# A change to a kernel

A Trainium2 kernel in Tile for eight cores. Each change is traced through the code before it is run; then its result is given, and at the end why.

## The inputs

From the reference program:

~~~python
kernel_name = 'mk_cond_seq_d2_seqx_r4_d69f15'
~~~

The reference program's inputs, by name, type and shape, before any split over the cores:

~~~text
x: bfloat16 [16, 256, 256]
cond_1024: bfloat16 [16, 256]
condB_cfgscale: bfloat16 [16]
L0_cond_norm_in_w: bfloat16 [256]
L0_cond_pre_w: bfloat16 [256, 256]
L0_cond_harm_w: bfloat16 [256, 16]
L0_cond_harm_b: bfloat16 [256]
L0_cond_style_w: bfloat16 [256, 256]
L0_cond_merge_w: bfloat16 [256, 512]
L0_cond_merge_b: bfloat16 [256]
L0_cond_ffn_w1: bfloat16 [1024, 256]
L0_cond_ffn_b1: bfloat16 [1024]
L0_cond_ffn_w2: bfloat16 [256, 1024]
L0_cond_ffn_b2: bfloat16 [256]
L0_cond_norm_out_w: bfloat16 [256]
L1_cond_W_ada: bfloat16 [256, 256]
L1_cond_b_ada: bfloat16 [256]
L1_cond_ln1_g: bfloat16 [256]
L1_cond_ln1_b: bfloat16 [256]
L1_cond_Wqkv: bfloat16 [3072, 256]
L1_cond_qn_g: bfloat16 [64]
L1_cond_qn_b: bfloat16 [64]
L1_cond_kn_g: bfloat16 [64]
L1_cond_kn_b: bfloat16 [64]
L1_cond_Wout: bfloat16 [256, 1024]
L1_cond_mlp_g: bfloat16 [256]
L1_cond_mlp_b: bfloat16 [256]
L1_cond_Wgate: bfloat16 [8, 256]
L1_cond_fc1s: bfloat16 [8, 1024, 256]
L1_cond_b1s: bfloat16 [8, 1024]
L1_cond_fc2s: bfloat16 [8, 256, 1024]
L1_cond_b2s: bfloat16 [8, 256]
~~~

## The kernel

This version passes the check below. Parts that the changes do not touch are left out, as marked.

~~~python
import numpy as np
import ml_dtypes
import concourse.bass as bass
from concourse import mybir
from concourse.libnrt import ArmIdentity, get_fabric
F32 = mybir.dt.float32
F16 = mybir.dt.float16
BF = mybir.dt.bfloat16
AF = mybir.ActivationFunctionType
OP = mybir.AluOpType
AX = mybir.AxisListType
ENG = mybir.EngineType
GROUPS = [list(range(8))]
CORES = ("core_a", "core_b", "hbm")
NPASS = 6
CAP = 96
NPC = 4
LAG = 8
RATE = 1
ND = 1
PACE = (1, 1, 1, 2, 2, 3)
def input_shard_spec():
    return {
        "x": (CORES, None, None),
        "cond_1024": (CORES, None),
        "condB_cfgscale": (CORES,),
        "L1_cond_fc1s": (CORES, None, None),
        "L1_cond_fc2s": (CORES, None, None),
        "L0_cond_ffn_w1": (CORES, None),
        "L0_cond_ffn_w2": (None, CORES),
        "L1_cond_Wout": (None, CORES),
    }
def _bf(a):
    return np.ascontiguousarray(a).astype(ml_dtypes.bfloat16)
def _consts():
    p = np.arange(128)
    ident = np.eye(128, dtype=np.float32)
    cent = np.eye(128, dtype=np.float32) - (p[:, None] // 64 == p[None, :] // 64) / 64.0
    T = 256
# ... lines 40 to 68 left out
    maskr = ((p % 16)[:, None] == np.arange(16)[None, :]).astype(np.float16)
    return _bf(cb1), _bf(cb2), _bf(selT.reshape(16, -1)), np.ascontiguousarray(cf), np.ascontiguousarray(maskr)
def kernel(tc, ins, outs):
    nc = tc.nc
    out = outs[0]
    PE, ACT, DVE, POOL, SP = nc.tensor, nc.scalar, nc.vector, nc.gpsimd, nc.sync
# ... lines 75 to 80 left out
    with tc.sbuf_pool(name="keep", bufs=1) as kp:
        def K(shape, dt, name):
            return kp.tile(shape, dt, name=name)
        CB1 = K([128, cb1_np.shape[1]], BF, "CB1")
        CB2 = K([128, cb2_np.shape[1]], BF, "CB2")
        CF = K([128, cf_np.shape[1]], F32, "CF")
        MR = K([128, 16], F16, "MR")
        b2all = K([8, 256], BF, "b2all")
        EXPO = K([128, 3], F32, "EXPO")
        E6, E5, ONE = EXPO[:, 0:1], EXPO[:, 1:2], EXPO[:, 2:3]
        VB = K([128, 24], F32, "VB")
        B1S = K([128, 64], F32, "B1S")
        tok = K([128, 4, 264], F32, "tok")
        gme = K([128, 8, 4], F32, "gme")
        gmx = K([128, 8, 4], F32, "gmx")
        gm = gme[:].rearrange("p e n -> p n e")
        WALL = K([128, 8, 4096], BF, "WALL")
        tokn = K([128, 4, 256], BF, "tokn")
        IDB, ONES, HST = CB1[:, 0:128], CB1[:, 640:768], CB1[0:16, 768:1024]
        FOLD = CB1[:, 128:640].rearrange("p (k t) -> p k t", k=2)
        CENT, TRI = CB2[:, 0:128], CB2[:, 128:256]
        SEL = CB2[:, 256:416]
        IOTAB = CB2[:, 416 : 416 + CAP]
        IDF, THR0, CPS, STEP = CF[:, 0:128], CF[:, 128:129], CF[:, 129 : 129 + NPASS], CF[:, 129 + NPASS : 129 + 2 * NPASS]
        SLOT = CF[0:CAP, 129 + 2 * NPASS : 130 + 2 * NPASS]
        B1, B2, BADA, LG, LB, MG, MLB = VB[:, 0:8], VB[:, 8:10], VB[:, 10:12], VB[:, 12:14], VB[:, 14:16], VB[:, 16:18], VB[:, 18:20]
        QB = VB[:, 20:21]
        fpool = tc.sbuf_pool(name="fr", bufs=1)
        fp = fpool.__enter__()
        fwork = tc.sbuf_pool(name="fw", bufs=2)
        wk = [fwork.__enter__()]
        front = tc.psum_pool(name="ps", bufs=1)
        ps = front.__enter__()
        share = {
            "aTa": "a", "q0": "a", "aTb": "b", "q1": "b", "LA": "c", "k0": "c", "LB": "d", "k1": "d",
# ... lines 116 to 118 left out
        def T(shape, dt, name):
            return fp.tile(shape, dt, name=name, tag=share.get(name, name))
        def W(shape, dt, tag, bufs=None):
            return wk[0].tile(shape, dt, name=tag, tag=tag, bufs=bufs)
        def A(shape=(128, 512), dt=F32):
            return ps.tile(list(shape), dt, name="A", tag="A", bufs=6)
# ... lines 125 to 135 left out
        SELT = SELTt[:].rearrange("p (t m) -> p t m", t=16)
        xt = T([128, 4, 256], BF, "xt")
        def vec(eng, tile_, row, key, n):
            eng.dma_start(out=tile_[row : row + n, :], in_=ins[key][:].rearrange("(c p) -> c p", p=128))
        def row(eng, dst, key):
            eng.dma_start(out=dst, in_=ins[key][:].rearrange("(o d) -> o d", o=1))
        def load_w(eng, name, key, ot, inn, pat="(t p) i -> p t i"):
            t = T([128, ot, inn], BF, name)
            eng.dma_start(out=t[:], in_=ins[key].rearrange(pat, p=128))
            return t
        TABLE = "natural_log_exp_and_others"
        ACT.preload_act_table_set(TABLE)
# ... lines 148 to 150 left out
        for _ in range(6):
            PE.matmul(pe_up[:], lhsT=sE[:, 0:128], rhs=sE[:], start=True, stop=True)
        for t_ in wrow + [b2row, SELTt]:
            DVE.memset(t_[:], 0.0)
# ... lines 155 to 200 left out
        def evac(dst, src, eng=None, scale=None, bias=None):
# ... lines 202 to 204 left out
            if eng == "v":
# ... lines 206 to 209 left out
                elif scale is None:
                    DVE.tensor_scalar(dst, src, bias, None, OP.add)
                else:
                    DVE.tensor_scalar(dst, src, scale, bias, OP.mult, OP.add)
            else:
                if scale is None and bias is None:
                    ACT.copy(dst, src)
                else:
                    ACT.activation(dst, src, AF.Identity, bias=0.0 if bias is None else bias, scale=1.0 if scale is None else scale)
        def transpose_rows(dst, src, ot, kc, scale=None, rhs=None, t0=0, eng=None):
            step = 8 if rhs is None else 4
            for c in range(kc):
                for g in range(0, ot, step):
                    n = min(step, ot - g)
                    pt = A([128, n, 128], BF if rhs is None else F32)
                    for i in range(n):
                        blk = src[:, t0 + g + i, c * 128 : (c + 1) * 128]
                        if rhs is None:
                            PE.transpose(pt[:, i, :], blk, IDB)
                        else:
                            PE.matmul(pt[:, i, :], lhsT=blk, rhs=rhs, start=True, stop=True)
                    evac(dst[:, c, g * 128 : (g + n) * 128], pt[:].rearrange("p n o -> p (n o)"), eng, scale=None if scale is None else scale(c))
                    yield
        def transpose_cols(dst, src, kc):
            for g in range(0, kc, 4):
                n = min(4, kc - g)
                pt = A([128, n, 256], BF)
                for i in range(n):
                    for o in range(2):
                        PE.transpose(pt[:, i, o * 128 : (o + 1) * 128], src[:, o, (g + i) * 128 : (g + i + 1) * 128], IDB)
                evac(dst[:, g : g + n, 0:256], pt[:])
                yield
        def rsqrt(dst, src, eps_, op=OP.add, tmp=None):
            tmp = dst if tmp is None else tmp
            if op == OP.max:
                DVE.tensor_scalar(tmp, src, eps_, None, op)
                ACT.activation(tmp, tmp, AF.Ln)
            else:
                ACT.activation(tmp, src, AF.Ln, bias=(E6 if eps_ == 1e-6 else E5)[0 : tmp.shape[0], :])
            ACT.activation(dst, tmp, AF.Exp, scale=-0.5)
        DVE.memset(EXPO[:, 0:1], 1e-6)
        DVE.memset(EXPO[:, 1:2], 1e-5)
        DVE.memset(EXPO[:, 2:3], 1.0)
        XR = T([128, 2, 264], BF, "XR")
        WGT = XR[:, :, 256:264]
        DVE.memset(XR[:], 0.0)
        VA = T([128, 10], F32, "VA")
        COND, NIW, HB, NOW = VA[:, 0:4], VA[:, 4:6], VA[:, 6:8], VA[:, 8:10]
# ... lines 258 to 263 left out
        SH1 = T([128, 8, 520], BF, "SH1")
        SH2 = T([128, 8, 1032], BF, "SH2")
        condT = T([128, 2, 2], BF, "condT")
        tgb = T([128, 2, 2], BF, "tgb")
# ... lines 268 to 271 left out
        FS = T([128, 4096], BF, "FS")
        def prep_gate():
            ph = A([16, 256], BF)
            for o in range(2):
                PE.transpose(ph[:, o * 128 : (o + 1) * 128], harm[:, o, :], IDB)
            hwT = T([16, 256], BF, "hwT")
            DVE.tensor_copy(hwT[:], ph[:])
# ... lines 279 to 282 left out
            for c in range(2):
                PE.matmul(pg[:, c, :], lhsT=hwT[:, c * 128 : (c + 1) * 128], rhs=HST, start=True, stop=True)
            yield from transpose_rows(preT, pre_n, 2, 2, scale=lambda c: NIW[:, c : c + 1], eng="v")
            for c in range(2):
# ... lines 287 to 292 left out
        def prep_dir():
            yield from transpose_rows(styT, sty_n, 2, 2, eng="v")
            ptg = A([128, 2, 2], F32)
            for m in range(2):
                for c in range(2):
                    PE.matmul(ptg[:, m, :], lhsT=styT[:, c, m * 128 : (m + 1) * 128], rhs=condT[:, c, :], start=(c == 0), stop=(c == 1))
            DVE.tensor_copy(tgb[:], ptg[:])
            ACT.activation(tsqb[:], ptg[:], AF.Square)
            ACT.activation(sg[:], condT[:], AF.Exp, scale=-1.0)
            prep_xr()
            yield
        def prep_target():
            pts = A([128, 2], F32)
            for c in range(2):
                PE.matmul(pts[:], lhsT=ONES, rhs=tsqb[:, c, :], start=(c == 0), stop=(c == 1))
            rsqrt(rnt[:], pts[:], 1e-24, OP.max, rnt[:])
            DVE.tensor_scalar(cfgh[:], cfgb[:], 2.0, -2.0, OP.min, OP.max)
            DVE.tensor_scalar(cfgh[:], cfgh[:], 0.5, None, OP.mult)
            DVE.tensor_scalar(omc[:], cfgh[:], -1.0, 1.0, OP.mult, OP.add)
            DVE.scalar_tensor_tensor(rnt[:], rnt[:], -1.0, cfgh[:], OP.mult, OP.mult)
            yield
        def prep_row():
            for b in range(2):
                pr = A([1, 256], F32)
                for c in range(2):
                    PE.matmul(pr[:], lhsT=tgb[:, c, b : b + 1], rhs=mrgT[:, 2 + c, :], start=(c == 0), stop=(c == 1))
                ACT.copy(wrow[b][0:1, :], pr[:])
            yield
        def prep_xr():
            pw = A([128, 2, 8], BF)
            for c in range(2):
                PE.transpose(pw[:, c, :], wg_n[:, c * 128 : (c + 1) * 128], IDB[0:8, 0:8])
            for c in range(2):
                DVE.tensor_copy(XR[:, c, c * 128 : (c + 1) * 128], IDB)
            DVE.tensor_copy(XR[:, :, 256:264], pw[:])
        def prep_share():
            p1 = A([128, 4, 128], BF)
            for c in range(2):
                PE.transpose(p1[:, c, :], w1p[:, c * 128 : (c + 1) * 128], IDB)
            for o in range(2):
                PE.transpose(p1[:, 2 + o, :], w2p[:, o, :], IDB)
            for c in range(2):
                ACT.activation(OWN1[:, c * 128 : (c + 1) * 128], p1[:, c, :], AF.Copy, scale=NOW[:, c : c + 1])
            ACT.copy(OWN1[:, 256:512], p1[:, 2:4, :].rearrange("p n o -> p (n o)"))
            pg = A([128, 8], F32)
            for c in range(2):
# ... lines 339 to 341 left out
        def prep_share2():
            pq = A([128, 4, 128], F32)
            for i in range(2):
                for c in range(2):
                    PE.matmul(pq[:, 2 * i + c, :], lhsT=qkvp[:, i, c * 128 : (c + 1) * 128], rhs=CENT, start=True, stop=True)
            evac(OWN2[:, 0:512], pq[:].rearrange("p n o -> p (n o)"), "s")
            p2 = A([128, 4, 128], BF)
            for c in range(2):
                PE.transpose(p2[:, c, :], qkvp[:, 2, c * 128 : (c + 1) * 128], IDB)
            for o in range(2):
                PE.transpose(p2[:, 2 + o, :], wop[:, o, :], IDB)
            ACT.copy(OWN2[:, 512:1024], p2[:].rearrange("p n o -> p (n o)"))
            po = A([128, 8], F32)
            for c in range(2):
                PE.matmul(po[:], lhsT=wop[:, c, :], rhs=WGT[:, c, :], start=(c == 0), stop=(c == 1))
            DVE.tensor_copy(OWN2[:, 1024:1032], po[:])
            with tc.collective(replica_groups=GROUPS, shared_outs=[SH1[:], SH2[:]], sems=2) as cc:
                i0 = cc.remote_dma_broadcast_einops(SH1[:], OWN1[:], remote_sem=cc.sems[0], repeat="R p f -> S p R f")
                i1 = cc.remote_dma_broadcast_einops(SH2[:], OWN2[:], remote_sem=cc.sems[1], repeat="R p f -> S p R f")
                cc.wait_inc(cc.sems[0], i0, acquire=[SH1[:]])
                cc.wait_inc(cc.sems[1], i1, acquire=[SH2[:]])
            yield
        def prep_ffn():
            pvb = A([128, 22], BF)
            PE.transpose(pvb[:], vpb[:], IDB[0:22, 0:22])
            DVE.tensor_copy(VB[:, 0:22], pvb[:])
            b2c = T([128, 2], BF, "b2c")
            DVE.tensor_copy(b2c[:], B2)
            pb2 = A([1, 8], F32)
            for c in range(2):
                PE.matmul(pb2[:], lhsT=b2c[:, c : c + 1], rhs=WGT[:, c, :], start=(c == 0), stop=(c == 1))
            DVE.tensor_copy(b2row[0:1, 256:264], pb2[:])
            yield
        def prep_shift():
            DVE.tensor_scalar(sg[:], sg[:], 1.0, None, OP.add)
            DVE.reciprocal(sg[:], sg[:])
            sil = T([128, 2, 2], BF, "sil")
# ... lines 379 to 385 left out
            lbb = T([128, 2], F32, "lbb")
            DVE.tensor_tensor(lbb[:], LB, BADA, OP.add)
            for m in range(2):
                DVE.tensor_scalar(sh[:, m, :], psh[:, m, :], lbb[:, m : m + 1], None, OP.add)
            yield
        def prep_gains():
            v_ = SELTt[0:16, 0:1024].rearrange("p (a d) -> p a d", d=64)
            for i in range(2):
                DVE.tensor_tensor(v_, v_, gains[:, i : i + 1, :].broadcast_to([16, 16, 64]), OP.mult)
            DVE.tensor_scalar(VB[:, 22:23], QB, VB[:, 21:22], 0.125, OP.mult, OP.mult)
            yield
        def prep_out():
            pvc = A([128, 64], BF)
            PE.transpose(pvc[:], vpc[:], IDB[0:64, 0:64])
            DVE.tensor_copy(B1S[:], pvc[:])
            yield
        def prep_fs(q):
            pt = A([128, 8, 128], BF)
            for i in range(8):
                if q < 2:
                    PE.transpose(pt[:, i, :], f1_n[:, i, q * 128 : (q + 1) * 128], IDB)
                else:
                    PE.transpose(pt[:, i, :], f2_n[:, i % 2, ((q - 2) * 4 + i // 2) * 128 : ((q - 2) * 4 + i // 2 + 1) * 128], IDB)
            yield
            DVE.tensor_copy(FS[:, q * 1024 : (q + 1) * 1024], pt[:].rearrange("p n o -> p (n o)"))
            yield
        def prep_expert():
            with tc.collective(replica_groups=GROUPS, shared_outs=[WALL[:]], sems=1) as cc:
                i0 = cc.remote_dma_broadcast_einops(WALL[:], FS[:], remote_sem=cc.sems[0], repeat="R p f -> S p R f")
                cc.wait_inc(cc.sems[0], i0, acquire=[WALL[:]])
        def background():
            pv = A([128, 10], BF)
            PE.transpose(pv[:], vpa[:], IDB[0:10, 0:10])
            DVE.tensor_copy(VA[:], pv[:])
            DVE.tensor_copy(condT[:].rearrange("p c b -> p b c"), COND.rearrange("p (b c) -> p b c", b=2))
# ... lines 421 to 450 left out
        def fill(n):
            for _ in range(n):
                done.add(next(bg, "end"))
        def need(name):
            while name not in done:
                fill(1)
        QA, QBB, QC, QD = (T([128, 2, 2, 512], BF, n) for n in ("LA", "LB", "LC", "LD"))
# ... lines 458 to 461 left out
        HB_ = (slice(0, 256), slice(256, 512))
        def lead():
# ... lines 464 to 474 left out
            for c in range(2):
                for j in range(4):
                    PE.transpose(px[:, c, j * 128 : (j + 1) * 128], xt[:, j, c * 128 : (c + 1) * 128], IDB)
            evac(xT[:], px[:], "v")
            for b in range(2):
# ... lines 480 to 483 left out
                evac(fT[:, :, HB_[b]], pf[:], "v" if b else "s")
                if not b:
                    fill(1)
            need("gate")
# ... lines 488 to 504 left out
            sc = W([128, 512], F32, "sc", 1)
            oms = W([128, 512], BF, "oms", 1)
            for b in range(2):
                DVE.tensor_scalar(rg[:, HB_[b]], pqs[:, HB_[b]], 1e-24, None, OP.max)
# ... lines 509 to 515 left out
            for b in range(2):
                h = HB_[b]
                DVE.scalar_tensor_tensor(sc[:, h], pd[:, h], rnt[:, b : b + 1], rg[:, h], OP.mult, OP.mult)
                DVE.tensor_scalar(oms[:, h], sc[:, h], omc[:, b : b + 1], None, OP.add)
                DVE.tensor_tensor(u[:, :, h], gT[:, :, h], oms[:, h].rearrange("p (o t) -> p o t", o=1).broadcast_to([128, 2, 256]), OP.mult)
            need("target")
            for b in range(2):
                DVE.tensor_scalar(sE[0:1, HB_[b]], sc[0:1, HB_[b]], -1.0, cfgh[0:1, b : b + 1], OP.mult, OP.add)
            for m in range(2):
                for c in range(2):
# ... lines 526 to 532 left out
            for m in range(2):
                PE.matmul(pr[:], lhsT=ONES, rhs=ysq[:, m, :], start=(m == 0), stop=(m == 1))
            ry = W([128, 512], BF, "oms", 1)
            ryf = W([128, 512], F32, "rg", 1)
            for b in range(2):
# ... lines 538 to 556 left out
        ZR = T([128, 2, 8, 2, 2, 1], F32, "ZR")
        redo = {}
        late = []
        def chain(b):
            x1, st, mv = (T([128, 2, w], F32, f"{n}{b}") for n, w in (("x1", 264), ("st", 6), ("mv", 2)))
            r1 = T([128, 2], F32, f"r1{b}")
            hn = T([128, 2, 256], BF, f"hn{b}")
            for n in range(2):
                pn = A([128, 264], F32)
                tt = slice(b * 256 + n * 128, b * 256 + (n + 1) * 128)
                PE.matmul(pn[:], lhsT=ONES, rhs=b2row[:], start=True, stop=False)
                for c in range(2):
                    PE.matmul(pn[:], lhsT=xT[:, c, tt], rhs=XR[:, c, :], start=False, stop=False)
# ... lines 570 to 574 left out
                DVE.bn_aggr(mv[:, n, :], st[:, n, :])
                evac(x1[:, n, :], pn[:], "s")
            rsqrt(r1[:], mv[:, :, 1], 1e-5)
            for n in range(2):
                DVE.tensor_scalar(hn[:, n, :], x1[:, n, 0:256], mv[:, n, 0:1], r1[:, n : n + 1], OP.subtract, OP.mult)
            yield 1
            hT = T([128, 2, 256], BF, f"hT{b}")
            phn = A([128, 2, 256], BF)
            for c in range(2):
                for n in range(2):
                    PE.transpose(phn[:, c, n * 128 : (n + 1) * 128], hn[:, n, c * 128 : (c + 1) * 128], IDB)
            for c in range(2):
                evac(hT[:, c, :], phn[:, c, :], "v", scale=LG[:, c : c + 1], bias=sh[:, c, b : b + 1])
            yield 1
            qh = T([128, 8, 256], BF, f"q{b}")
            kh = T([128, 8, 256], BF, f"k{b}")
            def qk(tp):
                return (qh if tp < 4 else kh)[:, 2 * (tp % 4) : 2 * (tp % 4) + 2, :]
            pvar = [None, None]
            sqs = []
            rB = [T([128, 256], BF, f"rB{i}{b}") for i in range(2)]
            def variance(tp):
                j = tp // 4
                if tp % 4 == 0:
                    pvar[j] = ps.tile([128, 256], F32, name="V", tag="V", bufs=2)
                for i in range(2):
                    t = 2 * (tp % 4) + i
                    PE.matmul(pvar[j][:], lhsT=SEL[:, 30 - 2 * t : 158 - 2 * t], rhs=sqs[tp][:, i, :], start=(t == 0), stop=(t == 7))
                if tp % 4 == 3:
                    rBf = W([128, 256], F32, "rBf", 1)
                    rsqrt(rB[j][:], pvar[j][:], 1e-5, tmp=rBf[:])
            def scale_pair(tp):
                pb = A([128, 2, 256])
                for i in range(2):
                    PE.matmul(pb[:, i, :], lhsT=SELT[:, 2 * tp + i, :], rhs=rB[tp // 4][:], start=True, stop=True)
                v_ = qk(tp)
                DVE.tensor_tensor(v_, pb[:], v_, OP.mult)
                if tp < 4:
                    DVE.tensor_scalar(v_, v_, VB[:, 22:23], None, OP.add)
            for tp in range(8):
                wo_ = 0 if tp < 4 else 256
                pq = A([128, 2, 256])
                for i in range(2):
                    m = (tp % 4) * 2 + i
                    for c in range(2):
                        PE.matmul(pq[:, i, :], lhsT=SH2[:, m, wo_ + c * 128 : wo_ + (c + 1) * 128], rhs=hT[:, c, :], start=(c == 0), stop=(c == 1))
                evac(qk(tp), pq[:], "s")
                sq = W([128, 2, 256], BF, "sq", 4)
# ... lines 623 to 631 left out
            variance(6)
            vS = T([128, 2, 16, 66], BF, f"vS{b}")
            POOL.memset(vS[:, :, :, 64:66], 1.0)
            for n in range(2):
                for hf in range(2):
                    pvv = A([128, 8, 64], F32)
                    for c in range(2):
                        PE.matmul(pvv[:].rearrange("p (r h) d -> p r (h d)", r=4), lhsT=hT[:, c, n * 128 : (n + 1) * 128], rhs=SH2[:, 4 * hf : 4 * hf + 4, 512 + c * 128 : 640 + c * 128], start=(c == 0), stop=(c == 1))
                    evac(vS[:, n, hf * 8 : (hf + 1) * 8, 0:64], pvv[:])
                    if not n:
                        if not hf:
                            variance(7)
                        else:
                            scale_pair(1)
                    else:
                        if not hf:
                            scale_pair(4)
                        else:
                            scale_pair(5)
                    yield 1
            oS = T([128, 2, 1024], BF, f"oS{b}")
            Ps = {}
            oT = T([128, 8, 256], BF, f"oT{b}")
            pw_ = []
            def flip_oT(t0):
                pt = A([128, 2, 256], BF)
                for t in range(2):
                    for n in range(2):
                        PE.transpose(pt[:, t, n * 128 : (n + 1) * 128], oS[:, n, (t0 + t) * 128 : (t0 + t + 1) * 128], IDB)
                evac(oT[:, t0 : t0 + 2, :], pt[:], "v" if t0 % 4 else "s")
            def project(t0):
                for n in range(2):
                    if t0 == 0:
                        pw_.append(A([128, 264], F32) if b else ps.tile([128, 264], F32, name="V", tag="V", bufs=2))
                    for t in range(t0, t0 + 2):
                        PE.matmul(pw_[n][:], lhsT=oT[:, t, n * 128 : (n + 1) * 128], rhs=SH2[:, t, 768:1032], start=(t == 0), stop=(t == 7))
            def attend(t):
                s = [A([128, 2, 256]) for _ in range(2)]
                for mt in range(2):
                    for hh in range(2):
                        PE.matmul(
                            s[hh][:, mt, :],
                            lhsT=kh[hh * 64 : hh * 64 + 64, t, mt * 128 : (mt + 1) * 128],
                            rhs=qh[hh * 64 : hh * 64 + 64, t, :],
                            start=True, stop=True,
                        )
                P = W([128, 2, 2, 256], BF, "P", 5)
                for hh in range(2):
                    ACT.activation(P[:, hh], s[hh][:], AF.Exp)
                Ps[t] = P
            def weigh(t):
                P = Ps[t]
                po = A([128, 2, 2, 66], F32)
                for nt in range(2):
                    for hh in range(2):
                        for mt in range(2):
                            PE.matmul(
                                po[:, nt, hh, :],
                                lhsT=P[:, hh, mt, nt * 128 : (nt + 1) * 128],
                                rhs=vS[:, mt, 2 * t + hh, :],
                                start=(mt == 0), stop=(mt == 1),
                            )
                rz = ZR[:, b, t]
                DVE.reciprocal(rz, po[:, :, :, 64:65])
                for nt in range(2):
                    DVE.tensor_tensor(
                        oS[:, nt, t * 128 : (t + 1) * 128].rearrange("p (h d) -> p h d", h=2),
                        po[:, nt, :, 0:64], rz[:, nt].broadcast_to([128, 2, 64]), OP.mult)
            for t in range(8):
                attend(t)
                if t < 2:
                    scale_pair(t + 2)
                    scale_pair(t + 6)
                yield 1
                if t:
                    weigh(t - 1)
                    yield 1
            for t0 in (0, 2, 4):
                flip_oT(t0)
            weigh(7)
            if b:
                zin = W([128, 64], F32, "sc", 1)
                zc = T([128, 1], BF, "zc")
                zv = ZR[:].rearrange("p b t n h o -> p (b t n h o)")
                DVE.tensor_scalar(zin[:], zv, 1e-20, None, OP.is_ge)
                DVE.scalar_tensor_tensor(zin[:], zv, 1e20, zin[:], OP.is_le, OP.mult, accum_out=zc[:])
            yield 1
            def residual():
                for n in range(2):
                    DVE.tensor_tensor(tok[:, 2 * b + n, 256:264], pw_[n][:, 256:264], x1[:, n, 256:264], OP.add)
                if b:
                    late[:] = [(pw_[n], x1) for n in range(2)]
                    return
                for n in range(2):
                    DVE.tensor_tensor(tok[:, n, 0:256], pw_[n][:, 0:256], x1[:, n, 0:256], OP.add)
                token_stats(0)
                token_stats(1)
            project(0)
            project(2)
            flip_oT(6)
            if b:
                pzc = A([1, 1])
                PE.matmul(pzc[:], lhsT=zc[:], rhs=ONES[:, 0:1], start=True, stop=True)
                DVE.tensor_copy(zint[:], pzc[:])
            project(4)
            project(6)
            residual()
            def exact():
                for h in range(16):
                    t, r = h // 2, slice(h % 2 * 64, h % 2 * 64 + 64)
                    for n in range(2):
                        s = A([128, 256])
                        PE.matmul(s[:], lhsT=qh[r, t, n * 128 : (n + 1) * 128], rhs=kh[r, t, :], start=True, stop=True)
                        m = W([128, 1], F32, "xm")
                        DVE.tensor_reduce(m[:], s[:], AX.X, OP.max)
                        DVE.tensor_scalar(m[:], m[:], -1.0, None, OP.mult)
                        P = W([128, 256], BF, "jk")
                        ACT.activation(P[:], s[:], AF.Exp, bias=m[:])
                        pt = A([128, 2, 128], BF)
                        for i in range(2):
                            PE.transpose(pt[:, i, :], P[:, i * 128 : (i + 1) * 128], IDB)
                        PT = W([128, 2, 128], BF, "oms", 1)
                        ACT.copy(PT[:], pt[:])
                        po = A([128, 66])
                        for i in range(2):
                            PE.matmul(po[:], lhsT=PT[:, i, :], rhs=vS[:, i, h, :], start=(i == 0), stop=(i == 1))
                        rz = W([128, 1], F32, "xz")
                        DVE.reciprocal(rz[:], po[:, 64:65])
                        DVE.tensor_scalar(oS[:, n, h * 64 : h * 64 + 64], po[:, 0:64], rz[:], None, OP.mult)
                for t0 in (0, 2, 4, 6):
                    flip_oT(t0)
                pw_.clear()
                for t0 in (0, 2, 4, 6):
                    project(t0)
                residual()
            redo[b] = exact
            yield 1
        def gating():
            def rest(n):
                DVE.tensor_tensor(tok[:, 2 + n, 0:256], late[n][0][:, 0:256], late[n][1][:, n, 0:256], OP.add)
            L = tok[:, :, 256:264]
            token_scale(0)
            token_norm(0, POOL, 0, 1)
            mx = W([128, 4, 1], F32, "mx", 1)
            DVE.tensor_reduce(mx[:], L, AX.X, OP.max)
            ge = W([128, 4, 8], F32, "ge", 1)
            DVE.tensor_tensor(ge[:], L, mx[:].broadcast_to([128, 4, 8]), OP.subtract)
            ACT.activation(ge[:], ge[:], AF.Exp)
            gs = W([128, 4, 1], F32, "gs", 1)
            rest(0)
            DVE.tensor_reduce(gs[:], ge[:], AX.X, OP.add)
            DVE.reciprocal(gs[:], gs[:])
            DVE.tensor_tensor(gm, ge[:], gs[:].broadcast_to([128, 4, 8]), OP.mult)
            POOL.tensor_copy(gmx[:], gme[:])
            rest(1)
            token_stats(2)
            token_stats(3)
            token_norm(0, DVE, 1, 2)
        zint = K([1, 1], mybir.dt.int32, "zint")
        tst = K([128, 4, 6], F32, "tst")
        tmv = K([128, 4, 2], F32, "tmv")
        trs = K([128, 4], F32, "trs")
        def token_stats(n):
            DVE.bn_stats(tst[:, n, :], tok[:, n, 0:256])
            DVE.bn_aggr(tmv[:, n, :], tst[:, n, :])
        def token_scale(b):
            tb = slice(2 * b, 2 * b + 2)
            rsqrt(trs[:, tb], tmv[:, tb, 1], 1e-5)
        def token_norm(b, eng=DVE, lo=0, hi=2):
            for n in range(2 * b + lo, 2 * b + hi):
                eng.tensor_scalar(tokn[:, n, :], tok[:, n, 0:256], tmv[:, n, 0:1], trs[:, n : n + 1], OP.subtract, OP.mult)
        order = tc.manual_schedule(engines={ENG.PE, ENG.Activation, ENG.DVE})
        order.__enter__()
        lead()
        c0, c1 = chain(0), chain(1)
        ahead = behind = 0
        live0 = live1 = True
        next(c0)
        next(c1)
        next(c0)
        next(c1)
        while live0 or live1:
            if live0:
                u = next(c0, "end")
                live0 = u != "end"
                ahead += u == 1
                fill(RATE)
            if (ahead >= LAG or not live0) and live1:
                live1 = next(c1, "end") != "end"
                ahead -= 1
                behind += 1
                fill(RATE)
        need("expert")
        order.__exit__(None, None, None)
        good = nc.values_load(zint[:], min_val=0, max_val=8192)
        with tc.If(good > 8191, preferred_fallthrough_block=True) as cmp:
            with tc.manual_schedule(engines={ENG.PE, ENG.Activation, ENG.DVE}):
                gating()
        with cmp.Else():
            for b in range(2):
                redo[b]()
            gating()
        order = tc.manual_schedule(engines={ENG.PE, ENG.Activation, ENG.DVE})
        order.__enter__()
        token_scale(1)
        front.__exit__(None, None, None)
        fwork.__exit__(None, None, None)
        fpool.__exit__(None, None, None)
        with (
            tc.sbuf_pool(name="bk", bufs=1, reuse_waits="tile") as bp,
            tc.sbuf_pool(name="bw", bufs=2, reuse_waits="tile") as bw,
            tc.psum_pool(name="pt", bufs=1, reuse_waits="tile") as pq2,
        ):
            wk[0] = bw
            def Q(shape, dt=F32):
                return pq2.tile(list(shape), dt, name="Q", tag="Q", bufs=3)
            def T(shape, dt, name):
                return bp.tile(shape, dt, name=name)
            VT = T([128, 8, 4], F32, "VT")
            VR = T([128, 4, 8, 16], F32, "VR")
            THR = T([128, 8], F32, "THR")
            every = T([128, 8, 4, 256], BF, "every")
            wal = [WALL[:, e] for e in range(8)]
            with tc.collective(replica_groups=GROUPS, shared_outs=[VT[:], THR[:], every[:]], sems=2 + NPC) as cc:
                i0 = cc.remote_dma_broadcast_einops(VT[:], gmx[:], remote_sem=cc.sems[0], rearrange="R P S F -> S P R F")
                def bank(i, shape=(128, 2, 256)):
                    return pq2.tile(list(shape), F32, name=f"acc{i}", tag=f"acc{i}", bufs=1)
                y0 = bank(0)
                V16 = bank(1, (128, 512))
                tokT = T([128, 2, 512], BF, "tokT")
                yd = [[(y0, 0), (y0, 1)]]
                def H():
                    return pq2.tile([128, 512], F32, name="H", tag="H", bufs=3)
                def token_flip(b):
                    pt = Q([128, 2, 256], BF)
                    for c in range(2):
                        for n in range(2):
                            PE.transpose(pt[:, c, n * 128 : (n + 1) * 128], tokn[:, 2 * b + n, c * 128 : (c + 1) * 128], IDB)
                    for c in range(2):
                        evac(tokT[:, c, HB_[b]], pt[:, c, :], "s", scale=MG[:, c : c + 1], bias=MLB[:, c : c + 1])
                def hidden(e, g, b, m0, nm):
                    ph_ = H()
                    for i in range(nm):
                        for c in range(2):
                            PE.matmul(ph_[:, i * 256 : (i + 1) * 256], lhsT=wal[e][:, c * 1024 + (m0 + i) * 128 : c * 1024 + (m0 + i + 1) * 128], rhs=tokT[:, c, HB_[b]], start=(c == 0), stop=(c == 1))
                    for i in range(nm):
                        ACT.activation(g[:, m0 + i, HB_[b]], ph_[:, i * 256 : (i + 1) * 256], AF.Gelu_apprx_tanh, bias=B1S[:, e * 8 + m0 + i : e * 8 + m0 + i + 1])
                def outer(e, g, n, k):
                    t_, i_ = yd[e][n]
                    PE.matmul(t_[:, i_, :], lhsT=g[:, k, n * 128 : (n + 1) * 128], rhs=wal[e][:, 2048 + k * 256 : 2048 + (k + 1) * 256], start=(k == 0), stop=(k == 7))
                def dense():
                    g = T([128, 8, 512], BF, "gd")
                    for m in range(0, 8, 2):
                        hidden(0, g, 0, m, 2)
                        yield
                    for m in range(0, 8, 2):
                        hidden(0, g, 1, m, 2)
                        yield
                        for k in range(4):
                            outer(0, g, m // 4, (m % 4) * 2 + k)
                        yield
                    y1 = pq2.tile([128, 2, 256], F32, name="H", tag="H", bufs=3)
                    yd[0] += [(y1, 0), (y1, 1)]
                    for n in (2, 3):
                        for k in range(8):
                            outer(0, g, n, k)
                            if k % 4 == 3:
                                yield
                dn = dense()
                def pace(n):
                    for _ in range(n):
                        next(dn, None)
                base = T([128, NPASS + 1], F32, "base")
                part = T([128, NPASS + 1], F32, "part")
                thr = T([128, 1], F32, "thr")
                DVE.tensor_copy(base[:, 0:1], THR0)
                DVE.memset(part[:, 0:1], 0.0)
                ACT.preload_act_table_set("gelu_apprx_tanh_and_others")
                token_flip(0)
                cc.wait_inc(cc.sems[0], i0, acquire=[VT[:]])
                for n in range(4):
                    DVE.tensor_copy(VR[:, n], VT[:, :, n : n + 1].broadcast_to([128, 8, 16]))
                    PE.transpose(V16[:, n * 128 : (n + 1) * 128], VR[:, n].rearrange("p r c -> p (r c)"), IDF)
                token_norm(1)
                token_flip(1)
                for k in range(NPASS):
# ... lines 918 to 921 left out
                    pc = Q([128, 16])
                    PE.matmul(pc[:], lhsT=cnt[:].broadcast_to([128, 128]), rhs=MR[:], start=True, stop=True)
                    jn = W([128, 16], F32, "jn")
                    DVE.scalar_tensor_tensor(base[:, k + 1 : k + 2], base[:, k : k + 1], part[:, k : k + 1], CPS[:, k : k + 1], OP.add, OP.add)
                    DVE.scalar_tensor_tensor(jn[:], pc[:], 512.0, STEP[:, k : k + 1].broadcast_to([128, 16]), OP.is_ge, OP.mult, accum_out=part[:, k + 1 : k + 2])
                DVE.tensor_tensor(thr[:], base[:, NPASS : NPASS + 1], part[:, NPASS : NPASS + 1], OP.add)
                i1 = cc.remote_dma_broadcast_einops(THR[:], thr[:], remote_sem=cc.sems[1], repeat="R p f -> S p (R f)")
                cc.wait_inc(cc.sems[1], i1, acquire=[THR[:]])
# ... lines 930 to 935 left out
                ppos = Q([128, 4, 8])
                PE.matmul(ppos[:], lhsT=TRI, rhs=mskb[:], start=True, stop=False)
                for n in range(1, 4):
                    PE.matmul(ppos[:, n:4], lhsT=ONES, rhs=mskb[:, 0 : 4 - n], start=False, stop=(n == 3))
# ... lines 940 to 947 left out
                def stage_s(e, pos=pos):
                    S = W([128, 4, CAP], BF, "S1", 4)
                    DVE.tensor_tensor(S[:], IOTAB.rearrange("p (o s) -> p o s", o=1).broadcast_to([128, 4, CAP]), pos[:, :, e : e + 1].broadcast_to([128, 4, CAP]), OP.is_equal)
                    Ss[e] = S
                def stage_t(e):
                    ST = W([CAP, 512], BF, "ST", 4)
                    DVE.tensor_scalar(ST[:], posB[:, e], SLOT, None, OP.is_equal)
                    STs[e] = ST
                def stage_a(e, pos=pos, flip=False):
                    if e not in Ss:
                        stage_s(e, pos)
                    S = Ss[e]
# ... lines 960 to 964 left out
                    for c in range(2):
                        DVE.tensor_scalar(xs[:, c, :], px_[:, c, :], MG[:, c : c + 1], MLB[:, c : c + 1], OP.mult, OP.add)
                    xsT[e] = xs
                    if not flip:
                        return
                    pst = Q([CAP, 4, 128], BF)
                    for n in range(4):
                        PE.transpose(pst[:, n, :], S[:, n, :], IDB)
                    ST = W([CAP, 512], BF, "ST", 4)
                    ACT.copy(ST[:], pst[:].rearrange("p n t -> p (n t)"))
                    STs[e] = ST
                def stage_b(e):
                    g = W([128, 8, CAP], BF, "hg", 2)
                    for hf in range(2):
                        ph_ = pq2.tile([128, 4, CAP], F32, name="H", tag="H", bufs=3)
                        for i in range(4):
                            m = hf * 4 + i
                            for c in range(2):
                                PE.matmul(ph_[:, i, :], lhsT=wal[e][:, c * 1024 + m * 128 : c * 1024 + (m + 1) * 128], rhs=xsT[e][:, c, :], start=(c == 0), stop=(c == 1))
                        hb = W([128, 4, CAP], F32, "hb", 2)
                        DVE.tensor_tensor(hb[:], ph_[:], B1S[:, e * 8 + hf * 4 : e * 8 + hf * 4 + 4].rearrange("p (m o) -> p m o", o=1).broadcast_to([128, 4, CAP]), OP.add)
                        ACT.activation(g[:, hf * 4 : hf * 4 + 4, :], hb[:], AF.Gelu_apprx_tanh)
                    hg[e] = g
                def stage_c(e):
                    py_ = Q([CAP, 257])
                    for k in range(8):
                        PE.matmul(py_[:, 0:256], lhsT=hg[e][:, k, :], rhs=wal[e][:, 2048 + k * 256 : 2048 + (k + 1) * 256], start=(k == 0), stop=(k == 7))
                    for n in range(4):
                        PE.matmul(py_[:, 256:257], lhsT=Ss[e][:, n, :], rhs=gmb[:, n, e : e + 1], start=(n == 0), stop=(n == 3))
                    wsl = W([CAP, 1], F32, "wsl", 2)
                    DVE.tensor_copy(wsl[:], py_[:, 256:257])
                    Y = W([CAP, 256], BF, "Y", 2)
                    evac(Y[:], py_[:, 0:256], "v" if e % 2 else "s", scale=wsl[:])
                    return Y
                def stage_d(e, Y, window=0):
                    if window:
                        for i in range(2):
                            pm = Q([128, 2, 256])
                            for n in range(2):
                                PE.matmul(pm[:, n, :], lhsT=STs[e][:, (2 * i + n) * 128 : (2 * i + n + 1) * 128], rhs=Y[:], start=True, stop=True)
                            DVE.tensor_tensor(tok[:, 2 * i : 2 * i + 2, 0:256], tok[:, 2 * i : 2 * i + 2, 0:256], pm[:], OP.add)
                        return
                    for n in range(4):
                        PE.matmul(acc[n // 2][:, n % 2, :], lhsT=STs[e][:, n * 128 : (n + 1) * 128], rhs=Y[:], start=False, stop=(e == 7 and n % 2 == 1))
                def every_token(lo, hi):
                    for e in range(ND):
                        for n in range(lo, hi):
                            t_, i_ = yd[e][n]
                            yb = W([128, 256], BF, "yb", 4)
                            ACT.activation(yb[:], t_[:, i_, :], AF.Identity, scale=gmm[:, n, e : e + 1])
                            POOL.tensor_tensor(tok[:, n, 0:256], tok[:, n, 0:256], yb[:], OP.add)
                ppT = Q([8, 4, 128], BF)
                for n in range(4):
                    PE.transpose(ppT[:, n, :], pos[:, n, :], IDB)
                posT = T([8, 4, 128], BF, "posT")
                ACT.copy(posT[:], ppT[:])
                posB = T([CAP, 8, 512], BF, "posB")
                posD = tc.dram_tile([8, 512], BF, name="posD")
# ... lines 1023 to 1030 left out
                for n in range(4):
                    PE.transpose(pgm[:, n, :], gmb[:, n, :], IDB)
                gmT = T([8, 4, 128], BF, "gmT")
                ACT.copy(gmT[:], pgm[:])
                every_token(0, 2)
                pace(1)
# ... lines 1037 to 1040 left out
                Y = None
# ... lines 1042 to 1071 left out
                def window(w):
                    posw = W([128, 4, 8], BF, "posw")
                    DVE.tensor_scalar(posw[:], posf[:], -1.0 * CAP * w, None, OP.add)
                    for e in range(ND, 8):
                        stage_s(e, posw)
                        stage_a(e, flip=True)
                        stage_b(e)
                        stage_d(e, stage_c(e), w)
                FO = T([128, 4, 256], BF, "FO")
                def total():
                    for n in range(4):
                        DVE.tensor_tensor(FO[:, n, :], acc[n // 2][:, n % 2, :], tok[:, n, 0:256], OP.add)
                with tc.If(crowd > CAP, preferred_fallthrough_block=False) as cmp:
                    window(1)
                    with tc.If(crowd > 2 * CAP):
                        for w in range(2, 6):
                            window(w)
                    total()
                with cmp.Else():
                    total()
                per = 4 // NPC
# ... lines 1093 to 1119 left out
~~~

## The check

Each version is built for the chip and then run in the instruction-level simulator with its race detector on. The run must end, and the outputs must be finite and agree with the reference within bounds. A version can fail by a data race, a semaphore race, a deadlock, NaN or inf, wrong values, a read of memory that it has not written, or a refusal by the build. The simulator fills memory that was never written with NaN and refuses most reads of bytes that still belong to an earlier tile. Tile gives a tile its slot at its first write; tiles of one tag take their slots in the order in which the code first writes them, while other ready work may be reordered; a deadlock over slots is found when the kernel is built.

## Change 1, to the kernel above

~~~diff
--- before.py
+++ after.py
@@ -736,38 +736,56 @@
             project(4)
             project(6)
             residual()
-            def exact():
-                for h in range(16):
-                    t, r = h // 2, slice(h % 2 * 64, h % 2 * 64 + 64)
+            vH = vS[:].rearrange("p i (t h) d -> p i t h d", h=2)
+            def V(shape, dt=F32):
+                return ps.tile(shape, dt, name="V", tag="V", bufs=2)
+            def exact(t):
+                kx = W([128, 256], BF, "xk", 1)
+                qx = W([128, 256], BF, "xq", 1)
+                DVE.tensor_copy(kx[:], kh[:, t, :])
+                DVE.tensor_copy(qx[:], qh[:, t, :])
+                for h in range(2):
+                    r = slice(h * 64, h * 64 + 64)
                     for n in range(2):
-                        s = A([128, 256])
-                        PE.matmul(s[:], lhsT=qh[r, t, n * 128 : (n + 1) * 128], rhs=kh[r, t, :], start=True, stop=True)
+                        s = V([128, 256])
+                        PE.matmul(s[:], lhsT=qx[r, n * 128 : (n + 1) * 128], rhs=kx[r, :], start=True, stop=True)
                         m = W([128, 1], F32, "xm")
                         DVE.tensor_reduce(m[:], s[:], AX.X, OP.max)
                         DVE.tensor_scalar(m[:], m[:], -1.0, None, OP.mult)
                         P = W([128, 256], BF, "jk")
                         ACT.activation(P[:], s[:], AF.Exp, bias=m[:])
-                        pt = A([128, 2, 128], BF)
+                        pt = V([128, 2, 128], BF)
                         for i in range(2):
                             PE.transpose(pt[:, i, :], P[:, i * 128 : (i + 1) * 128], IDB)
                         PT = W([128, 2, 128], BF, "oms", 1)
                         ACT.copy(PT[:], pt[:])
-                        po = A([128, 66])
+                        po = V([128, 66])
                         for i in range(2):
-                            PE.matmul(po[:], lhsT=PT[:, i, :], rhs=vS[:, i, h, :], start=(i == 0), stop=(i == 1))
+                            PE.matmul(po[:], lhsT=PT[:, i, :], rhs=vH[:, i, t, h, :], start=(i == 0), stop=(i == 1))
                         rz = W([128, 1], F32, "xz")
                         DVE.reciprocal(rz[:], po[:, 64:65])
-                        DVE.tensor_scalar(oS[:, n, h * 64 : h * 64 + 64], po[:, 0:64], rz[:], None, OP.mult)
-                for t0 in (0, 2, 4, 6):
-                    flip_oT(t0)
-                pw_.clear()
-                for t0 in (0, 2, 4, 6):
-                    project(t0)
-                residual()
-            redo[b] = exact
+                        DVE.tensor_scalar(oX[:, n, h * 64 : h * 64 + 64], po[:, 0:64], rz[:], None, OP.mult)
+                pt = V([128, 2, 128], BF)
+                for n in range(2):
+                    PE.transpose(pt[:, n, :], oX[:, n, :], IDB)
+                PT = W([128, 2, 128], BF, "oms", 1)
+                ACT.copy(PT[:], pt[:])
+                for n in range(2):
+                    pw = V([128, 264], F32)
+                    PE.matmul(pw[:], lhsT=PT[:, n, :], rhs=SH2[:, t, 768:1032], start=True, stop=True)
+                    DVE.tensor_tensor(x1[:, n, :], x1[:, n, :], pw[:], OP.add)
+            oX = T([128, 2, 128], BF, f"oX{b}")
+            def settle():
+                DVE.tensor_copy(tok[:, 2 * b : 2 * b + 2, :], x1[:])
+                if not b:
+                    token_stats(0)
+                    token_stats(1)
+            redo[b] = exact, settle
             yield 1
         def gating():
             def rest(n):
+                if not late:
+                    return
                 DVE.tensor_tensor(tok[:, 2 + n, 0:256], late[n][0][:, 0:256], late[n][1][:, n, 0:256], OP.add)
             L = tok[:, :, 256:264]
             token_scale(0)
@@ -828,8 +846,12 @@
             with tc.manual_schedule(engines={ENG.PE, ENG.Activation, ENG.DVE}):
                 gating()
         with cmp.Else():
+            with tc.For_i(0, 8, 1) as t:
+                for b in range(2):
+                    redo[b][0](t)
+            late.clear()
             for b in range(2):
-                redo[b]()
+                redo[b][1]()
             gating()
         order = tc.manual_schedule(engines={ENG.PE, ENG.Activation, ENG.DVE})
         order.__enter__()
~~~

### Trace

1. The hunks, in order.
- Hunk 1a: adds `vH`, a five-dimension view of `vS`, and a helper `V` that takes PSUM tiles under tag "V" (bufs=2).
- Hunk 1b: `exact()` becomes `exact(t)`. New SBUF tags "xk" and "xq" (512 bytes per partition each). `s`, `pt`, `po` move from tag "A" to "V". `kh`, `qh`, `vH`, `SH2` are indexed by `t`. The output goes to `oX` instead of `oS`.
- Hunk 1c: `flip_oT`, `project`, `residual` leave the redo path. A transpose of `oX`, a per-`t` projection into `pw`, and an in-place add to `x1` replace them.
- Hunk 1d: `oX{b}` (512 bytes) and `settle` are added; `redo[b]` becomes a pair; `rest` gets an early return on an empty `late`.
- Hunk 2: Else runs `tc.For_i(0, 8, 1)` over both batches, clears `late`, settles, then calls `gating()`.

2. The view. `vS` is [128, 2, 16, 66]; "(t h)" with h=2 gives [128, 2, 8, 2, 66]. `vH[:, i, t, h, :]` starts at element i*1056 + t*132 + h*66. At t=0, h=0 that is head 0; at t=3, h=1 it is head 7; at t=7, h=1 it is head 15, ending at 1056 for i=0. This equals the old `vS[:, i, h, :]` with h = 2t+h. All later dimensions move along the partition row, which the Trainium skill's SBUF page requires. Column 64 is still the ones column written by `POOL.memset(vS[:, :, :, 64:66], 1.0)`.

3. The run-time index. The operands with a register offset are `kh[:, t, :]` and `qh[:, t, :]` on VectorE, and `vH[...]` and `SH2[:, t, 768:1032]` as moving operands. The stationary operands are static: `qx[r, ...]`, `PT[:, i, :]`, `PT[:, n, :]`. No partition index depends on `t`. With t from 0 to 7 the last `SH2` element is 7*1032 + 1031 = 8255, the last of 8*1032. Element sizes are two bytes and all offsets count whole elements. Bounds and partition rules hold.

4. Does the score matmul keep its operands paired? For h=1, `r` is 64..127 in both `qx` and `kx`, so both start at partition 64. `qx[r, n*128 : ...]` is [64, 128], `kx[r, :]` is [64, 256], and `s` is [128, 256], 1024 bytes, within one bank. The contents are those that `attend` used: scaled `qh` and `kh`.

5. PSUM slots. "A" has 6 banks and "V" has 2, as before, so no bank is added. Could "V" still be held? Its old users are `pvar` and, for b=0, `pw_`. `pvar` is last read by `rsqrt` in `variance`; the b=0 `pw_` is last read in `residual()`, whose b=0 branch consumes both tiles before the If. Both "V" slots are therefore released before Else.

6. "V" rotation by hand. For (h,n)=(0,0): `s` takes slot 0, `pt` slot 1, `po` slot 0 once `DVE.tensor_reduce` and the Exp have read `s`. The next `s` takes slot 1 after `ACT.copy(PT[:], pt[:])`. The third tile never needs a slot whose reader comes after it: `po` needs `PT`, which needs `pt`, which needs `P`, which is made from `s`, and by then `s` has no reader left. After 12 such tiles come `pt`, `pw`, `pw`: 15 per batch, 30 per trip. The first `pw` needs the slot of the preceding `po`, whose last reader is the final `oX` write and precedes the transpose. No cycle appears.

7. What of the b=1 `pw_` tiles in "A", kept in `late`? Else now takes no "A" tile, so they cannot block anything there. The If branch reads them in `rest`; Else does not read them. Order of Python execution: the If body is traced with `late` full, and `late.clear()` runs afterwards, so the fast path keeps both adds. That closes the concern that clearing a list could strip `rest` from the If branch.

8. SBUF tags. "oms" has one buffer and now two kinds of use, `PT` in the head loop and `PT` after it. Each is [128, 2, 128] BF, no larger than the earlier [128, 512] BF. The second copy waits for the last `po` matmuls; those finish before `oX` is complete, so the chain is acyclic. "xk" and "xq" have one buffer each, rewritten for b=1 after b=0's score matmuls. Growth is about 2 KiB per partition; the total cannot be formed because several tiles are left out.

9. `oX` is named after `def exact` but before `exact` is called, so the closure finds it. The later `def T` under the "bk" pool rebinds the kernel's `T`, but `oX` was made while the chain ran. Within a trip, four writes cover n in {0,1} and columns 0..63 and 64..127, all 256 columns, before `PE.transpose(pt[:, n, :], oX[:, n, :], IDB)`. Nothing unwritten is read. Its first write lies inside the loop though the tile was made outside; all accesses are inside the same body, and each trip writes all 256 columns before the transpose reads them, so no value crosses the back edge.

10. Projection. `pt[:, n, :]` is [feature, token]; `PT[:, n, :]` as stationary with `SH2[:, t, 768:1032]` gives [token, 264], matching `project`'s `oT[:, t, n...]` times `SH2[:, t, 768:1032]`. Each `pw` has start and stop set, so it depends on no older written-bits. The add takes `pw` from PSUM and `x1` from SBUF: one PSUM tensor input, legal on VectorE. After t=7, `x1` holds its residual plus eight contributions, the same sum as the accumulation in `pw_`, in fp32.

11. `x1` as accumulator. Could it hold something other than the pre-attention residual? It is written by `evac(x1[:, n, :], pn[:], "s")`, and `residual` only reads it, writing `tok`. So trip 0 starts from the right value. Accumulation across trips goes through SBUF, ordered by the back edge: by default a drain and all-engine barrier.

12. `settle` copies [128, 2, 264] into `tok[:, 2b:2b+2, :]`, covering the 256 channels and the 8 logits. For b=0 the statistics of rows 0 and 1 are redone; for b=1 `gating` calls `token_stats(2)` and `token_stats(3)` after `rest`, which now returns at once. So `gating` reads complete data. The old exact values and the new ones are the same function.

13. Loop inside Else. Are semaphores of earlier collectives disturbed? The expert broadcast is waited on by `cc.wait_inc(cc.sems[0], i0, acquire=[WALL[:]])`, traced before the If, and the next broadcast is traced after Else. No collective lies in the loop. The loop resets Tile's own semaphores between barriers. The Trainium skill does not say how a loop nested in a branch is built, so that acceptance stays an open builder question. The Else body runs only if `good` is at most 8191; all 64 × 128 = 8192 flags being set takes the If branch, whose emitted instructions are unchanged.

14. Weighing. No fault is found on either path. The riskiest new access is the moving operand `vH[:, i, t, h, :]` with a register offset; the layout 132t + 66h within a row closes it on bounds. Remaining doubt is space and the builder's treatment of a loop under Else. The forecast is a pass.

Verdict before the run: it passes the check (chance of passing: 73 in 100).

### Result

The version passed the check.

## Why change 1 passed

A near version deadlocked:

~~~text
concourse.bass_interp.DeadlockException: Deadlock detected!
Tile A_1447 (needed by I-1431, BassTileLoopBlock from kernel.py::847) is waiting for a slot of tag 'A' (without tag= or offset=, a tile's tag is its name) of pool 'ps' (bufs=6); only 2 of that tag's slots are held (by A_1362, A_1365), but this control-flow block can't start until as many are free as its body uses.
If the tiles on a line above must be live at the same time, raise bufs= for their tag or give some of them another tag.
Core 0 deadlocked waiting for tile slot A_1447 (space=PSUM, bytes=262144, tag=Some("A_ps_117")) in instruction I-1431
[cut]
~~~

From that version to this one:

~~~diff
--- before.py
+++ after.py
@@ -738,4 +738,6 @@
             residual()
             vH = vS[:].rearrange("p i (t h) d -> p i t h d", h=2)
+            def V(shape, dt=F32):
+                return ps.tile(shape, dt, name="V", tag="V", bufs=2)
             def exact(t):
                 kx = W([128, 256], BF, "xk", 1)
@@ -746,5 +748,5 @@
                     r = slice(h * 64, h * 64 + 64)
                     for n in range(2):
-                        s = A([128, 256])
+                        s = V([128, 256])
                         PE.matmul(s[:], lhsT=qx[r, n * 128 : (n + 1) * 128], rhs=kx[r, :], start=True, stop=True)
                         m = W([128, 1], F32, "xm")
@@ -753,10 +755,10 @@
                         P = W([128, 256], BF, "jk")
                         ACT.activation(P[:], s[:], AF.Exp, bias=m[:])
-                        pt = A([128, 2, 128], BF)
+                        pt = V([128, 2, 128], BF)
                         for i in range(2):
                             PE.transpose(pt[:, i, :], P[:, i * 128 : (i + 1) * 128], IDB)
                         PT = W([128, 2, 128], BF, "oms", 1)
                         ACT.copy(PT[:], pt[:])
-                        po = A([128, 66])
+                        po = V([128, 66])
                         for i in range(2):
                             PE.matmul(po[:], lhsT=PT[:, i, :], rhs=vH[:, i, t, h, :], start=(i == 0), stop=(i == 1))
@@ -764,5 +766,5 @@
                         DVE.reciprocal(rz[:], po[:, 64:65])
                         DVE.tensor_scalar(oX[:, n, h * 64 : h * 64 + 64], po[:, 0:64], rz[:], None, OP.mult)
-                pt = A([128, 2, 128], BF)
+                pt = V([128, 2, 128], BF)
                 for n in range(2):
                     PE.transpose(pt[:, n, :], oX[:, n, :], IDB)
@@ -770,5 +772,5 @@
                 ACT.copy(PT[:], pt[:])
                 for n in range(2):
-                    pw = A([128, 264], F32)
+                    pw = V([128, 264], F32)
                     PE.matmul(pw[:], lhsT=PT[:, n, :], rhs=SH2[:, t, 768:1032], start=True, stop=True)
                     DVE.tensor_tensor(x1[:, n, :], x1[:, n, :], pw[:], OP.add)
~~~

The easiest place to break was PSUM slots for the new loop. The message gives the rule: a control-flow block cannot start until as many slots of a tag are free "as its body uses". In the near version the loop's `s`, `pt`, `po` and `pw` came from `A`, tag "A", bufs=6. Two of those slots were held, by A_1362 and A_1365, so the block never started.

The holders are likely batch 1's two `pw_` tiles: `pw_.append(A([128, 264], F32) if b else ...)`. `residual()` with b=1 returns after filling `late`, and their 256 main columns are read only by `rest` inside `gating()`. They therefore outlive the start of the conditional.

Here `V` takes every loop tile from tag "V", bufs=2. Its earlier users are finished before the conditional: `pvar` is last read by `rsqrt`, and batch 0's `pw_` by the `residual()` adds into `tok`. Both slots can be free when the block asks. In the body each tile's last reader comes before the tile two places later needs its slot.

The old `exact()` also used `A`, but in unrolled code with no loop block around it. The arithmetic carries over: `vH` selects head 2t+h, and `x1` gathers eight projections.

On a chip. No chip run of this version is shown, and a pass in the simulator leaves that open.

The trace in hindsight. The forecast was right. Steps 5 to 7 decided it: "V" is free before Else, its rotation has no cycle, and the held "A" tiles are not wanted by the loop. They asked who holds slots but did not state the message's rule that the whole block waits for its slots.

Step 8 holds: each `PT` is 512 bytes per partition, no larger than the 1024 of `oms` and `ry`, the earlier tiles of that tag. Step 13 misreads `cc.wait_inc(cc.sems[0], i0, acquire=[WALL[:]])` as a wait done before the If: the call only declares the count, and this core's later accesses to `WALL` wait for it. The printed ones come after Else, so the expert broadcast may still be landing when the loop starts. No number is wrong: 12 + 3 = 15 tiles per batch, 30 per trip, last `SH2` element 8255.

The result settles step 13's builder question and step 8's space doubt. Whether the simulator run entered Else is not shown.

To carry over. When unrolled work moves into a Tile loop, count for each tag the slots its body uses against those still held by tiles read later, since the message shows that the whole block waits for them.
